# A change to a kernel

A Trainium2 kernel in Tile. Each change is traced through the code before it is run; then its result is given, and at the end why.

## The kernel

This version passes the check below. Parts that the changes do not touch are left out, as marked.

~~~python
from collections import deque
from contextlib import ExitStack
import concourse.bass as bass
import concourse.tile as tile
from concourse import mybir
from concourse.masks import make_identity
from concourse._compat import with_exitstack
F32 = mybir.dt.float32
F32R = mybir.dt.float32r
I32 = mybir.dt.int32
AF = mybir.ActivationFunctionType
ALU = mybir.AluOpType
AX = mybir.AxisListType
PSUM = bass.MemoryType.PSUM
P = 128
C = 128
EPS = 1e-5
BLK = 512
NT = BLK // P
IMG = 64
DI = 64
NST = 16
DH = 32
NH = 4
NE = 8
ATT_SCALE = 1.0 / (128.0**0.5)
SCORE_MAX = 50.0
VALUE_MAX = 1e12
@with_exitstack
def conv_mamba_attn_moe_kernel(ctx: ExitStack, tc: tile.TileContext, t: dict):
    nc = tc.nc
    x, out = t["x"], t["out"]
    B, _, L = x.shape
    NB = L // BLK
    NTILE = L // P
    ROWS = BLK // IMG
    const = ctx.enter_context(tc.tile_pool(name="const", bufs=1))
    small = ctx.enter_context(tc.tile_pool(name="small", bufs=4))
    dram = ctx.enter_context(tc.tile_pool(name="dram", bufs=2, space=bass.MemoryType.DRAM))
    tsave = dram.tile([B, P, NTILE * C], F32, name="tsave", bufs=1)
    setup = ExitStack()
    scratch = setup.enter_context(tc.tile_pool(name="scratch", bufs=1))
    def load(name, shape=None, src=None, eng=nc.sync, pool=const):
        src = t[name] if src is None else src
        w = pool.tile(list(shape or src.shape), F32, name=f"w_{name}")
        eng.dma_start(out=w, in_=src)
        return w
    ident = const.tile([P, P], F32, name="ident")
    make_identity(nc, ident)
    ones = const.tile([1, P], F32, name="ones")
    nc.gpsimd.memset(ones, 1.0)
    mhalf = const.tile([P, NT], F32, name="mhalf")
    nc.gpsimd.memset(mhalf, -0.5)
    rev = const.tile([P, NE], F32, name="rev")
# ... lines 55 to 69 left out
    taps = const.tile([P, 9, P], F32, name="taps")
    for k in range(9):
        nc.vector.tensor_scalar_mul(taps[:, k, :], ident, fc1w[:, k : k + 1])
    inxc = const.tile([P, 2, P], F32, name="inxc")
# ... lines 74 to 76 left out
    amat = const.tile([P, NST], F32, name="amat")
    nc.scalar.activation(amat, alog, AF.Exp)
    nc.vector.tensor_scalar_mul(amat, amat, -1.0)
    wdt = const.tile([P, P], F32, name="wdt")
    crow = const.tile([P, C], F32, name="crow")
    general = const.tile([1, 1], I32, name="general")
    with (
        tc.tile_pool(name="bound", bufs=1) as bd,
        tc.tile_pool(name="ps_w", bufs=2, space=PSUM) as ps_w,
    ):
        pw = ps_w.tile([P, P], F32, name="pw")
        nc.tensor.matmul(pw, lhsT=xdt, rhs=dtT, start=True, stop=True)
        nc.vector.tensor_copy(wdt, pw)
        pw = ps_w.tile([P, P], F32, name="pw")
        nc.tensor.matmul(pw[0:1, :], lhsT=bvc, rhs=wp, start=True, stop=True)
        crow1 = bd.tile([1, C], F32, name="crow1")
        nc.vector.tensor_add(crow1, pw[0:1, :], bp)
        pw = ps_w.tile([P, P], F32, name="pw")
        nc.tensor.matmul(pw, lhsT=ones, rhs=crow1, start=True, stop=True)
        nc.vector.tensor_copy(crow, pw)
        sq = bd.tile([P, 2 * NH + 1], F32, name="sq")
        nc.vector.memset(sq, 0.0)
        bsq = bd.tile([DH, 2 * NH], F32, name="bsq")
        for i, (w, bias) in enumerate(((wqn, bqn), (wkn, bkn))):
            for h in range(NH):
                r = slice(DH * h, DH * h + DH)
                pw = ps_w.tile([P, P], F32, name="pw")
                nc.tensor.matmul(pw[0:DH, 0:DH], lhsT=w[:, r], rhs=w[:, r], start=True, stop=True)
                g = bd.tile([DH, DH], F32, name="g", bufs=2)
                nc.vector.tensor_copy(g, pw[0:DH, 0:DH])
                pw = ps_w.tile([P, P], F32, name="pw")
# ... lines 108 to 114 left out
        g = bd.tile([P, C], F32, name="gv")
        nc.vector.tensor_mul(g, wv, wv)
        nc.vector.tensor_reduce(sq[:, 2 * NH : 2 * NH + 1], g, AX.X, ALU.add)
        col1 = bd.tile([P, 1], F32, name="col1")
        nc.vector.memset(col1, 1.0)
        pw = ps_w.tile([P, P], F32, name="pw")
        nc.tensor.matmul(pw[0:1, 0 : 2 * NH + 1], lhsT=col1, rhs=sq, start=True, stop=True)
        norm = bd.tile([1, 2 * NH + 1], F32, name="norm")
        nc.vector.tensor_copy(norm, pw[0:1, 0 : 2 * NH + 1])
        pw = ps_w.tile([P, P], F32, name="pw")
        nc.tensor.matmul(pw[0:1, 0 : 2 * NH], lhsT=col1[0:DH, :], rhs=bsq, start=True, stop=True)
        bnorm = bd.tile([1, 2 * NH], F32, name="bnorm")
        nc.vector.tensor_copy(bnorm, pw[0:1, 0 : 2 * NH])
        power = bd.tile([1, 4 * NH], F32, name="power")
        nc.gpsimd.memset(power[:, 0 : 2 * NH], 0.125)
        nc.gpsimd.memset(power[:, 2 * NH :], 0.5)
        wn = bd.tile([1, 2 * NH], F32, name="wn")
        nc.gpsimd.tensor_tensor(wn, norm[:, 0 : 2 * NH], power[:, 0 : 2 * NH], ALU.pow)
        nc.gpsimd.tensor_tensor(bnorm, bnorm, power[:, 2 * NH :], ALU.pow)
        most = bd.tile([1, 2 * NH], F32, name="most")
        nc.vector.scalar_tensor_tensor(most, wn, 1.001 * float(C) ** 0.5, bnorm, ALU.mult, ALU.add)
        score = bd.tile([1, NH], F32, name="score")
        nc.vector.tensor_mul(score, most[:, 0:NH], most[:, NH:])
        fine = bd.tile([1, NH + 1], F32, name="fine")
# ... lines 139 to 142 left out
        ok = bd.tile([1, 1], F32, name="ok")
# ... lines 144 to 147 left out
    def any_scores(whole, tok):
        wq, wk, bq, bk, bv, bp = (load(k, pool=whole) for k in ("wq", "wk", "bq", "bk", "bv", "bp"))
        def normalised(src, psum):
            st = small.tile([P, NT, 6], F32, name="st")
            mv = small.tile([P, NT, 2], F32, name="mv")
# ... lines 153 to 156 left out
            rs = small.tile([P, NT], F32, name="rs")
            nc.gpsimd.tensor_scalar_add(rs, mv[:, :, 1], EPS)
            nc.gpsimd.tensor_tensor(rs, rs, mhalf, ALU.pow)
            xt = tok.tile([P, NT, C], F32, name="xt")
# ... lines 161 to 165 left out
        def transposed(src, psum):
            ps = psum.tile([P, BLK], F32, tag="work", name="ps_t")
            for j in range(NT):
                nc.tensor.transpose(ps[:, j * P : (j + 1) * P], src[:, j, :], ident)
            return ps
        def summed(ps, terms):
            for i, (lhsT, rhs) in enumerate(terms):
                nc.tensor.matmul(ps, lhsT=lhsT, rhs=rhs, start=i == 0, stop=i == len(terms) - 1)
        def experts(o, t_tok, xf, lg):
            if True:
                with (
                    tc.tile_pool(name="moe", bufs=2) as moe,
                    tc.tile_pool(name="ps_ex", bufs=2, space=PSUM) as ps_ex,
                    tc.tile_pool(name="ps_moe", bufs=2, space=PSUM) as psum,
                ):
                    wide = [P, NTILE, NE]
                    def routed(name, last=NE):
                        return moe.tile([P, NTILE, last], F32, name=name, bufs=1)
# ... lines 184 to 192 left out
                    def largest(src, tag):
                        top, f, pick = routed(f"top{tag}", 1), routed(f"f{tag}", 1), routed(f"pick{tag}")
                        nc.vector.tensor_reduce(top, src, AX.X, ALU.max)
                        nc.vector.tensor_tensor(pick, src, top.to_broadcast(wide), ALU.is_equal)
                        nc.vector.tensor_mul(pick, pick, revb)
                        nc.vector.tensor_reduce(f, pick, AX.X, ALU.max)
                        nc.vector.tensor_tensor(pick, pick, f.to_broadcast(wide), ALU.is_equal)
                        return top, pick
# ... lines 201 to 210 left out
                    for i in range(NB):
                        for j in range(NT):
                            k = NT * i + j
                            ex = ps_ex.tile([P, NE, C], F32, name="ex")
# ... lines 215 to 226 left out
                        ps = psum.tile([P, BLK], F32, tag="work", name="ps_p")
# ... lines 228 to 231 left out
                        prT = moe.tile([NE, BLK], F32, name="prT")
                        nc.scalar.copy(prT, ps[0:NE, :])
                        ps = psum.tile([P, BLK], F32, tag="work", name="ps_f")
                        nc.tensor.matmul(ps, lhsT=eb8, rhs=prT, start=True, stop=False)
# ... lines 236 to 240 left out
                        res = moe.tile([P, BLK], F32, name="res")
                        nc.scalar.copy(res, ps)
                        nc.sync.dma_start(out=o[:, i * BLK : (i + 1) * BLK], in_=res)
        def layer1_any(o, t_tok, xa):
            with ExitStack() as es:
                att = es.enter_context(tc.tile_pool(name="att", bufs=1))
                qT = [att.tile([P, L], F32, name=f"qT{hp}") for hp in range(2)]
                kT = [att.tile([P, L], F32, name=f"kT{hp}") for hp in range(2)]
                v = att.tile([P, NTILE, NH, 2 * DH], F32, name="v")
                nc.gpsimd.memset(v[:, :, :, DH:], 1.0)
                lg = att.tile([P, NTILE, NE], F32, name="lg")
                with tc.tile_pool(name="ps_qkv", bufs=4, space=PSUM) as psum:
                    for i in range(NB):
                        s = slice(i * BLK, (i + 1) * BLK)
                        for hp in range(2):
                            for dst, w, bias in ((qT, wq, bq), (kT, wk, bk)):
                                ps = psum.tile([P, BLK], F32, tag="work", name="ps_qk")
# ... lines 258 to 261 left out
                        ps = psum.tile([P, NT, NH, DH], F32, tag="work", name="ps_v")
# ... lines 263 to 268 left out
                xf = whole.tile([P, L], F32, tag="xcm", name="xf")
                with (
                    tc.tile_pool(name="sm", bufs=2) as sm,
                    tc.tile_pool(name="ps_sc", bufs=3, space=PSUM) as ps_sc,
                    tc.tile_pool(name="ps_av", bufs=1, space=PSUM) as ps_av,
                    tc.tile_pool(name="ps_att", bufs=1, space=PSUM) as psum,
                ):
                    def row_max(qb):
                        mx = sm.tile([P, NH, NT, NB], F32, name="mx")
                        for hp in range(2):
                            for j in range(NT):
                                k = NT * qb + j
                                for kb in range(NB):
                                    sc = ps_sc.tile([P, 2, BLK], F32, tag="sc", name="sc1")
# ... lines 283 to 293 left out
                        neg = sm.tile([P, NH, NT], F32, name="neg")
                        nc.vector.tensor_reduce(neg, mx, AX.X, ALU.max, negate=True)
                        for h in range(NH):
                            r = 64 * (h % 2) + DH
                            ps = psum.tile([P, BLK], F32, tag="work", name="ps_m")
# ... lines 299 to 306 left out
                    def attended(qb, sums):
                        s = slice(qb * BLK, (qb + 1) * BLK)
                        for hp in range(2):
                            av = ps_av.tile([P, BLK], F32, name="av")
                            for k in range(NTILE):
                                sc = ps_sc.tile([P, 2, BLK], F32, tag="sc", name="sc2")
# ... lines 313 to 318 left out
                                pT = sm.tile([P, 2, BLK], F32, name="pT")
# ... lines 320 to 326 left out
                            avs = sm.tile([P, BLK], F32, name=f"avs{hp}")
                            nc.scalar.copy(avs, av)
                            sums.append(avs)
                    def closed(qb, sums):
                        ao = tok.tile([P, NT, NH, DH], F32, name="ao", bufs=1)
                        for j in range(NT):
                            ps = psum.tile([P, NH, 2 * DH], F32, tag="work", name="ps_a")
# ... lines 334 to 338 left out
                            rden = small.tile([P, NH, 1], F32, name="rden")
# ... lines 340 to 343 left out
                        aT = sm.tile([P, BLK], F32, name="aT", bufs=1)
                        nc.scalar.copy(aT, transposed(ao.rearrange("p j h d -> p j (h d)"), psum))
                        ps = psum.tile([P, NT, C], F32, tag="work", name="ps_o")
                        for j in range(NT):
                            summed(ps[:, j, :], [(aT[:, j * P : (j + 1) * P], wp), (ones, bp)])
                        tt = t_tok[:, NT * qb : NT * (qb + 1), :]
                        nc.vector.tensor_add(tt, ps, tt)
                        nc.scalar.copy(xf[:, qb * BLK : (qb + 1) * BLK], normalised(tt, psum))
                        ps = psum.tile([P, NT, NE], F32, tag="work", name="ps_r")
                        for j in range(NT):
# ... lines 354 to 362 left out
                    for _ in row_max(0):
                        pass
                    for qb in range(NB):
                        ahead = row_max(qb + 1) if qb + 1 < NB else iter(())
                        sums = []
                        for _ in attended(qb, sums):
                            next(ahead, None)
                        for _ in ahead:
                            pass
# ... lines 372 to 375 left out
    def queued(ins):
        e = ins.ins.engine
        if e in last:
            tc.add_manual_dep(
                ins.ins, last[e],
                mybir.DependencyInfo(mybir.DependencyClass.NoSync, mybir.DependencyReason.DATA),
                reason="order",
            )
        last[e] = ins.ins.name
        return ins
    class Queue:
        def __init__(self, engine):
            self.engine = engine
        def __getattr__(self, name):
            op = getattr(self.engine, name)
            return lambda *args, **kw: queued(op(*args, **kw))
# ... lines 392 to 394 left out
    def mm(out, lhsT, rhs, start=True, stop=True):
        tensor.matmul(out, lhsT=lhsT, rhs=rhs, start=start, stop=stop)
    def summed(ps, terms):
        for i, (lhsT, rhs) in enumerate(terms):
            mm(ps, lhsT, rhs, i == 0, i == len(terms) - 1)
    outgoing = []
    def send(out, in_, slots=1):
        outgoing.append([slots, out, in_])
    def flush():
        for entry in outgoing:
            entry[0] -= 1
            if entry[0] == 0:
                sync.dma_start(out=entry[1], in_=entry[2])
        outgoing[:] = [entry for entry in outgoing if entry[0]]
    main = ExitStack()
    def pool(name, bufs=1, space=None):
        return main.enter_context(
            tc.tile_pool(name=name, bufs=bufs, **({} if space is None else {"space": space}))
        )
# ... lines 414 to 416 left out
    def work(lane, shape=None):
        return ps_work.tile(shape or [P, BLK], F32, tag=f"work{lane}", name=f"ps_{lane}")
    def tmp(lane, name, shape=None):
        return side.tile(shape or [P, BLK], F32, tag=f"tmp{lane}", name=name, bufs=4)
    def transposed(lane, src):
        ps = work(lane)
        for j in range(NT):
            tensor.transpose(ps[:, j * P : (j + 1) * P], src[:, j, :], ident)
        return ps
    def by_tile(src):
        return src.rearrange("p (j c) -> p j c", c=P)
    def normalised(lane, src):
        st = small.tile([P, NT, 6], F32, name=f"st{lane}")
        mv = small.tile([P, NT, 2], F32, name=f"mv{lane}")
# ... lines 431 to 434 left out
        rs = small.tile([P, NT], F32, name=f"rs{lane}")
        vector.tensor_scalar_add(rs, mv[:, :, 1], EPS)
        shift = small.tile([P, NT], F32, name=f"shift{lane}")
# ... lines 438 to 452 left out
    IMAGE = "p (r w) -> p r w"
    def load_x(src, i, name):
        xs = side.tile([P, BLK], F32, tag="xs", name=name, bufs=4)
        sync.dma_start(out=xs, in_=src[:, i * BLK : (i + 1) * BLK])
        return xs
    def group_norm(b):
        gst = small.tile([P, NB, 6], F32, name="gst", bufs=1)
        ahead = [load_x(x[b], i, "xg") for i in range(2)]
        yield
        yield
        for i in range(0, NB, 2):
            now = ahead
            if i + 2 < NB:
                ahead = [load_x(x[b], i + 2 + u, "xg") for u in range(2)]
            yield
# ... lines 468 to 470 left out
        gmv = small.tile([P, 2], F32, name="gmv", bufs=1)
# ... lines 472 to 475 left out
        gm = small.tile([P, 1], F32, name="gm", bufs=2)
        vector.tensor_copy(gm, ps[:, 0:1])
        gd = small.tile([P, 1], F32, name="gd", bufs=1)
        vector.tensor_sub(gd, gmv[:, 0:1], gm)
        gv = small.tile([P, 1], F32, name="gv", bufs=1)
# ... lines 481 to 485 left out
        gr = small.tile([P, 1], F32, name="gr", bufs=2)
# ... lines 487 to 490 left out
    def first_norm(b, i, lane):
# ... lines 492 to 503 left out
        y0 = mix.tile([P, ROWS + 2, IMG + 2], F32, name="y0", bufs=4)
# ... lines 505 to 510 left out
        else:
# ... lines 512 to 515 left out
            gpsimd.tensor_copy(y0[:, 0, inner], above[:, ROWS, inner])
        if i == NB - 1:
            gpsimd.memset(y0[:, ROWS + 1, inner], 0.0)
        y0_of[b, i] = y0
        yield
    def y0_rows(b, i, dr=1, dc=1):
        return y0_of[b, i][:, dr : dr + ROWS, dc : dc + IMG]
    def conv(b, i):
# ... lines 524 to 526 left out
        def tap(k):
            y0 = y0_rows(b, i, k // 3, k % 3)
            w = fc1w[:, k : k + 1]
            if b == 0:
                mm(hr, taps[:, k, :], y0, k == 0, k == 8)
            elif k == 0:
                vector.tensor_scalar(hr, y0, w, fc1b, ALU.mult, ALU.add)
            else:
                vector.scalar_tensor_tensor(hr, y0, w, hr, ALU.mult, ALU.add)
# ... lines 536 to 568 left out
        xn = mix.tile([P, 3 + BLK], F32, name="xn", bufs=3)
# ... lines 570 to 575 left out
        pairs = mix.tile([P, 2, 2 + BLK], F32, name="pairs")
# ... lines 577 to 586 left out
    def inputs(b, i, p):
# ... lines 588 to 598 left out
        xin = mix.tile([P, BLK], F32, name="xin", bufs=2)
        scalar.activation(xin, ps, AF.Silu, bias=cb)
        zs = mix.tile([P, BLK], F32, name="zs", bufs=4)
# ... lines 602 to 609 left out
        bc = tmp("Y", "bc")[0:DI, :]
        scalar.copy(bc, pb[0:DI, :])
        bcd = dram.tile([2, NST, 2 * BLK], F32, name="bcd", bufs=4)
        send(bcd.rearrange("c n (k q) -> (c n k) q", k=2), bc)
# ... lines 614 to 618 left out
        delta = mix.tile([P, BLK], F32, name="delta", bufs=2)
# ... lines 620 to 622 left out
        du = mix.tile([P, BLK], F32, name="du", bufs=2)
# ... lines 624 to 632 left out
    states = [mix.tile([P, 2, NST], F32, name=f"state{k}") for k in range(2)]
    def fetched(b, i, p, n):
        bcd = in_of[b, i, p][4]
        w = mix.tile([P, 2, BLK], F32, name="rows", bufs=4)
        sync.dma_start(
            out=w.rearrange("p k q -> p (k q)"),
            in_=bcd[:, n, :][None].to_broadcast([DI, 2, 2 * BLK]),
        )
        return w
    def decayed(b, i, p, n):
        da = mix.tile([P, BLK], F32, name="da", bufs=3)
        scalar.activation(da, in_of[b, i, p][2], AF.Exp, scale=amat[:, n : n + 1])
        return da
    def driven(b, i, p, n, w):
        du = in_of[b, i, p][3]
        h = mix.tile([P, BLK], F32, name="h", bufs=3)
        vector.tensor_mul(h, w[:, 0, :], du)
        return h
    def scan(b, i, p, n, w, da, h):
        vector.tensor_tensor_scan(
            out=h, data0=da, data1=h, initial=0.0 if i == 0 else states[b % 2][:, p, n : n + 1],
            op0=ALU.mult, op1=ALU.add,
        )
        hc = mix.tile([P, BLK], F32, name="hc", bufs=5)
        vector.tensor_mul(hc, w[:, 1, :], h)
        return hc
    def scanned(b, i, p, y):
        xin, zs, delta, du, bcd = in_of.pop((b, i, p))
        vector.scalar_tensor_tensor(xin, xin, dsk, y, ALU.mult, ALU.add)
        gpsimd.tensor_mul(zs, xin, zs)
        gated[b, i, p] = zs
    def turned_on(y, term, first, last):
        for j in range(NT):
            s = slice(j * P, (j + 1) * P)
            tensor.matmul(
                y[:, s], lhsT=term[:, s], rhs=ident, start=first and j == 0,
                stop=last and j == NT - 1, is_transpose=True,
            )
    def summed_up(b, i, p, y):
        scanned(b, i, p, y)
        done.add(("scan", b, i, p))
        if p == 1:
            lanes["X"].appendleft((("closed", b, i), closed(b, i), []))
    def turned_back(b, i, p, yT):
        y = ps_y.tile([P, BLK], F32, name="y")
        for j in range(NT):
            tensor.transpose(y[:, j * P : (j + 1) * P], yT[:, j * P : (j + 1) * P], ident)
        summed_up(b, i, p, y)
    vst = side.tile([P, NH, NT, 2 * DH], F32, name="vst")
    gpsimd.memset(vst[:, :, :, DH:], 1.0)
    def closed(b, i):
        if i == 0:
            kqv[b] = [], [], [], dram.tile([P, NTILE * C], F32, name="td", bufs=3)
        kd, qd, vd, td = kqv[b]
        j, u = divmod(i, 2)
        if u == 0:
            kd.append(dram.tile([P, 2, 2 * BLK], F32, name=f"kd{j}"))
            qd.append(dram.tile([P, 2, 2, 2 * BLK], F32, name=f"qd{j}"))
            vd.append(dram.tile([NH, 2, P, NT * 2 * DH], F32, name=f"vd{j}"))
# ... lines 692 to 727 left out
        tt = side.tile([P, NT, C], F32, name="tt")
# ... lines 729 to 736 left out
        xa = tmp("X", "xa")
        scalar.copy(xa, ps)
        yield
        for d, w, bias in ((kd, wkn, bkn), (qd, wqn, bqn)):
# ... lines 741 to 743 left out
            hi = side.tile([P, BLK], F32R, name="hi", bufs=2)
            vector.tensor_scalar(hi, ps, bias, None, ALU.add)
            lo = side.tile([P, BLK], F32R, name="lo", bufs=2)
# ... lines 747 to 763 left out
    STEP = 2
    def queries(b, qp, h):
        qs = att.tile([P, 2 * BLK], F32R, name="qs", bufs=2)
        src = kqv[b][1][qp][DH * h : DH * h + DH].rearrange("d a r l -> (d a r) l")
        sync.dma_start(out=qs.bitcast(F32), in_=src)
        return qs
    def keys(b, h, k, u, n):
        ks = att.tile([P, 2 * BLK], F32R, name="ks", bufs=3)
        src = kqv[b][0][k][DH * h : DH * h + DH].rearrange("d a l -> (d a) l")
        src = src[:, u * BLK : (u + n) * BLK]
        sync.dma_start(
            out=ks[:, : n * BLK].bitcast(F32),
            in_=src[:, None, :].to_broadcast([2 * DH, 2, n * BLK]),
        )
        return ks
    def values(b, h, k, u, n):
        v = att.tile([P, 2, NT, 2 * DH], F32, name="v", bufs=3)
        sync.dma_start(
            out=v[:, :n].rearrange("p i j d -> p i (j d)"),
            in_=kqv[b][2][k][h, u : u + n].rearrange("i p q -> p i q"),
        )
        return v
    RUNS = (
# ... lines 787 to 789 left out
    def ready(b, part):
        last = max(2 * part[0] + 1, 2 * part[2] + part[3] + part[4] - 1)
        return all(("closed", b, i) in done for i in range(last + 1))
    def attention(b):
        seen, parts = {}, []
        for q, lo, hi in RUNS:
# ... lines 796 to 798 left out
            for h in range(NH):
                for k0, k1 in zip(cuts, cuts[1:]):
                    parts.append((
                        q, h, k0 // 2, k0 % 2, k1 - k0, k0 == lo, k1 == hi, known > 0,
                        seen[q] == NB,
                    ))
        assert all(n == NB for n in seen.values())
        def load(part, qs=None):
            q, h, k, u, n = part[:5]
            if qs is None:
                qs = queries(b, q, h)
            return qs, keys(b, h, k, u, n), values(b, h, k, u, n)
        prev = None
        ahead = None
        for at, part in enumerate(parts):
            q, h, k, _, n, first, last, more, final = part
            if ahead is None:
                while not ready(b, part):
# ... lines 817 to 822 left out
            for g in range(0, NT * n, STEP):
                if g == 0 and last:
                    prev = None
                    if more:
                        prev = att.tile([P, BLK], F32, name="prev", bufs=2)
                        sync.dma_start(out=prev, in_=partial.pop((b, q, h)))
                if g >= NT * n - 3 * STEP and ahead is None and at + 1 < len(parts):
                    nxt = parts[at + 1]
                    if ready(b, nxt):
                        ahead = load(nxt, qs if nxt[:2] == (q, h) and not nxt[5] else None)
                pTs = []
                for j in range(g, g + STEP):
                    sc = ps_sc.tile([P, 2, BLK], F32, name="sc")
# ... lines 836 to 840 left out
                    pT = att.tile([P, 2, BLK], F32, name="pT", bufs=4)
                    scalar.activation(pT, sc, AF.Exp, scale=ATT_SCALE)
                    pTs.append((v[:, j // NT, j % NT, :], pT))
                yield (
                    b, q, h, pTs, first and g == 0, last and g + STEP == NT * n, prev, final,
                )
    sums, partial, total, inverse, later = [None], {}, {}, {}, deque()
    def weighted(group):
        b, q, h, pTs, first, last, prev, final = group
        if first:
            sums[0] = ps_av.tile([P, BLK], F32, name="av")
        av = sums[0]
        for k, (v, pT) in enumerate(pTs):
            for u in range(2):
                mm(
                    av[64 * u : 64 * u + 2 * DH, :], v, pT[:, u, :],
                    first and k == 0, last and k == STEP - 1,
                )
        if last:
            avs = att.tile([P, BLK], F32, name="avs", bufs=2)
            scalar.copy(avs, av)
            if prev is not None:
                gpsimd.tensor_add(avs, avs, prev)
            if not final:
                partial[b, q, h] = dram.tile([P, BLK], F32, name=f"avd{q}{h}")
                send(partial[b, q, h], avs, 3)
                return
            if h == 0:
                total[b, q] = dram.tile([2, 2, NH, DH, BLK], F32, name=f"total{q}")
            d = total[b, q]
            send(d[:, :, h].rearrange("u k r q -> (u k) r q"), avs, 3)
            if h == NH - 1:
                work_left = inverted(b, q)
                later.extend((slot + n, work_left) for n in (4, 6, 8))
    def inverted(b, q):
        den = small.tile([P, 2 * NH * BLK // P], F32, name="den", bufs=1)
        n = den.shape[1]
        for u in range(2):
            sync.dma_start(
                out=den[DI * u : DI * u + DI, :],
                in_=total[b, q][u, 1, :, 0].rearrange("h (a n) -> h a n", n=n),
            )
        yield
        vector.reciprocal(den, den)
        inverse[b, q] = d = dram.tile([2, NH, BLK], F32, name="inverse", bufs=4)
        send(d.rearrange("u h (a n) -> (u h a) n", n=n), den)
        yield
        for u in range(2):
            lanes["X"].append((
                ("out", b, 2 * q + u), lambda lane, i=2 * q + u: finished(b, i, lane), [],
            ))
        yield
    def finished(b, qb, lane):
        q, u = divmod(qb, 2)
        td = kqv[b][3]
        s = slice(qb * BLK, (qb + 1) * BLK)
        acc = side.tile([P, NT, C], F32, name="acc", bufs=2)
        aT, inv = tmp(lane, "aT"), tmp(lane, "inv")
        sync.dma_start(out=aT, in_=total[b, q][u, 0].rearrange("h d q -> (h d) q"))
        sync.dma_start(
            out=inv, in_=inverse[b, q][u][:, None, :].to_broadcast([NH, DH, BLK])
        )
        sync.dma_start(out=acc.rearrange("p j c -> p (j c)"), in_=td[:, s])
        yield
        yield
        yield
        vector.tensor_mul(aT, aT, inv)
        yield
        ps = work(lane, [P, NT, C])
        for j in range(NT):
            mm(ps[:, j, :], aT[:, j * P : (j + 1) * P], wp)
        yield
        vector.tensor_add(acc, ps, acc)
        xt = yield from normalised(lane, acc)
        ps = transposed(lane, xt)
        yield
        xf = tmp(lane, "xf")
        scalar.copy(xf, ps)
        yield
        ps = work(lane, [P, NT, NE])
        for j in range(NT):
            mm(ps[:, j, :], xf[:, j * P : (j + 1) * P], rw)
        wide = [P, NT, NE]
        def routed(name, n=NE):
            return small.tile([P, NT, n], F32, name=f"{name}{lane}", bufs=1)
        yield
        pr = routed("pr")
        vector.tensor_add(pr, ps, rb[:, None, :].to_broadcast(wide))
        m = routed("m", 1)
        vector.tensor_reduce(m, pr, AX.X, ALU.max)
        vector.tensor_sub(pr, pr, m.to_broadcast(wide))
        yield
        yield
        scalar.activation(pr, pr, AF.Exp)
        yield
        yield
        revb = rev[:, None, :].to_broadcast(wide)
        def largest(src, tag):
            top, f, pick = routed(f"top{tag}", 1), routed(f"f{tag}", 1), routed(f"pick{tag}")
            vector.tensor_reduce(top, src, AX.X, ALU.max)
            vector.tensor_tensor(pick, src, top.to_broadcast(wide), ALU.is_equal)
            vector.tensor_mul(pick, pick, revb)
            vector.tensor_reduce(f, pick, AX.X, ALU.max)
            vector.tensor_tensor(pick, pick, f.to_broadcast(wide), ALU.is_equal)
            return top, pick
        top1, pick1 = largest(pr, 1)
        rest = routed("rest")
        vector.scalar_tensor_tensor(rest, pick1, -2.0, pr, ALU.mult, ALU.add)
        top2, pick2 = largest(rest, 2)
        vector.tensor_add(pick1, pick1, pick2)
        vector.tensor_mul(pr, pr, pick1)
        vector.tensor_add(top1, top1, top2)
        vector.reciprocal(top1, top1)
        vector.tensor_mul(pr, pr, top1.to_broadcast(wide))
        yield
        ps = work(lane)
        for j in range(NT):
            tensor.transpose(ps[0:NE, j * P : (j + 1) * P], pr[:, j, :], ident)
        yield
        prT = tmp(lane, "prT")[0:NE, :]
        scalar.copy(prT, ps[0:NE, :])
        shares = dram.tile([NE, BLK], F32, name=f"shares{lane}")
        send(shares, prT)
        yield
        def share(e):
            if lane == "X":
                w = side.tile([P, 2, BLK], F32, name="share", bufs=3)
            else:
                w = mix.tile([P, 2, BLK], F32, tag="rows", name="share", bufs=4)
            sync.dma_start(
                out=w.rearrange("p k q -> p (k q)"),
                in_=shares[e : e + 2].rearrange("e q -> (e q)")[None].to_broadcast([P, 2 * BLK]),
            )
            return w
        ps = work(lane)
        mm(ps, eb8, prT, True, False)
        for j in range(NT):
            mm(ps[:, j * P : (j + 1) * P], acc[:, j, :], ident, False, j == NT - 1)
        yield
        res = tmp(lane, "res")
        scalar.copy(res, ps)
        yield
        ahead = deque(share(e) for e in (0, 2))
        yield
        yield
        for e in range(0, NE, 2):
            if e + 4 < NE:
                ahead.append(share(e + 4))
            yield
            w = ahead.popleft()
            if e:
                vector.tensor_add(res, res, ps)
            vector.tensor_mul(w, w, xf[:, None, :].to_broadcast([P, 2, BLK]))
            yield
            ps = work(lane)
            for u in range(2):
                mm(ps, ew[:, e + u, :], w[:, u, :], u == 0, u == 1)
        yield
        vector.tensor_add(res, res, ps)
        send(out[b][:, s], res, 2)
        yield
    lanes, done, running = {"X": deque(), "Y": deque()}, set(), {}
    inside = {"X": False, "Y": False}
    def advance(lane, second):
        if inside[lane] != second:
            return False
        while True:
            if lane not in running:
                tasks = lanes[lane] if lanes[lane] or slot < len(units) else lanes["X"]
                if not tasks or not all(k in done for k in tasks[0][2]):
                    return False
                if (
                    tasks[0][0][0] == "out" and slot < len(units) + 4
                    and not 2 <= slot % (2 * NST) < NST + 2
                ):
                    return False
                key, stages, _ = tasks.popleft()
                running[lane] = key, stages(lane) if callable(stages) else stages
            key, stages = running[lane]
            try:
                next(stages)
                inside[lane] = not second
                return True
            except StopIteration:
                assert not second
                done.add(key)
                del running[lane]
    def until(key):
        while key not in done:
            flush()
            count = len(done)
            moved = [
                advance(*half) for half in (("X", True), ("Y", False), ("Y", True), ("X", False))
            ]
            assert any(moved) or len(done) > count, key
    blocks = [(b, i) for b in range(B) for i in range(NB)]
    def before(k, n):
        return [("freed", *blocks[k - n])] if k >= n else []
    X, Y = lanes["X"], lanes["Y"]
    def upper(k):
        b, i = blocks[k]
        if i == 0:
            Y.append((("group", b), group_norm(b), []))
        if k != 1:
            Y.append((("y0", b, i), first_norm(b, i, "Y"), before(k, 4)))
    X.append((("y0", *blocks[1]), first_norm(*blocks[1], "X"), [("y0", *blocks[0])]))
    for k in range(-2, len(blocks)):
        if 0 <= k:
            b, i = blocks[k]
            Y.append((("in", b, i, 1), inputs(b, i, 1), [("scan", *blocks[k - 1], 1)] if k else []))
        if k + 2 < len(blocks):
            b, i = blocks[k + 2]
            if k + 2 == 0 or i > 0:
                upper(k + 2)
        if 0 <= k + 1 < len(blocks):
            b, i = blocks[k + 1]
            below = [("y0", b, i + 1)] if i < NB - 1 else []
            Y.append((("xn", b, i), conv(b, i), before(k + 1, 3) + below))
            Y.append((
                ("in", b, i, 0), inputs(b, i, 0),
                before(k + 1, 2) + ([("scan", *blocks[k], 0)] if k >= 0 else []),
            ))
        if 0 < k + 2 < len(blocks) and blocks[k + 2][1] == 0:
            upper(k + 2)
    left = [None]
    def attention_groups():
        for b in range(B):
            yield from attention(b)
        left.clear()
    groups = attention_groups()
    units = [(b, i, p, n) for b, i in blocks for p in range(2) for n in range(NST)]
    ALONE = NB // 2 * 2 * NST
    rows, decays, old, due, closing = {}, {}, None, deque(), deque()
    y_of, waiting, slot = {}, None, 0
    while slot < len(units) or due or closing or waiting or left or later or lanes["X"] or running:
        flush()
        for ahead in range(slot if slot == 0 else slot + 3, min(slot + 4, len(units))):
            until(("in", *units[ahead][:3]))
            rows[ahead] = fetched(*units[ahead])
        if old:
            (b, i, p, n), h = old
            if i < NB - 1:
                scalar.copy(states[b % 2][:, p, n : n + 1], h[:, BLK - 1 : BLK])
            old = None
        for ahead in range(slot if slot == 0 else slot + 2, min(slot + 3, len(units))):
            decays[ahead] = decayed(*units[ahead])
        group = next(groups, None)
        unit = units[slot] if slot < len(units) else None
        if unit:
            w = rows.pop(slot)
            h = driven(*unit, w)
        advance("X", True)
        if unit:
            hc = scan(*unit, w, decays.pop(slot), h)
            old = unit, h
            late = slot >= ALONE and unit[3] == 0
            due.append((slot + 1 + late, unit, hc, unit[3] == 0))
        advance("Y", False)
        while closing and closing[0][0] <= slot:
            turned_back(*closing.popleft()[1:])
        while due and due[0][0] <= slot:
            at, unit, term, first = due.popleft()
            b, i, p, n = unit
            if first:
                y_of[b, i, p] = ps_y.tile([P, BLK], F32, name="y")
            y, ends = y_of[b, i, p], n == NST - 1
            if at <= ALONE:
                mm(y, ident, term, first, ends)
                if ends:
                    summed_up(b, i, p, y_of.pop((b, i, p)))
            else:
                turned_on(y, term, first, ends)
                if ends:
                    yT = mix.tile([P, BLK], F32, name="yT")
                    scalar.copy(yT, y_of.pop((b, i, p)))
                    closing.append((slot + 1, b, i, p, yT))
        advance("Y", True)
        if waiting:
            weighted(waiting)
        waiting = group
        advance("X", False)
        while later and later[0][0] <= slot:
            next(later.popleft()[1])
        slot += 1
    while outgoing:
        flush()
    main.close()
    with tc.If(nc.values_load(general[0:1, 0:1]) > 0):
        again = ExitStack()
        whole = again.enter_context(tc.tile_pool(name="whole", bufs=1))
        tok = again.enter_context(tc.tile_pool(name="tok", bufs=2))
        layer1_any, anew = any_scores(whole, tok)
        with tc.For_i(0, B, 1) as b:
            t_tok = whole.tile([P, NTILE, C], F32, name="t_tok")
            xa = whole.tile([P, L], F32, tag="xcm", name="xa")
            nc.sync.dma_start(
                out=t_tok.rearrange("p k c -> p (k c)"),
                in_=tsave[bass.ds(b, 1)].rearrange("o p q -> (o p) q"),
            )
            with tc.tile_pool(name="ps_again", bufs=4, space=PSUM) as psum:
                for i in range(NB):
                    ps = anew(t_tok[:, NT * i : NT * (i + 1), :], psum)
                    nc.scalar.copy(xa[:, i * BLK : (i + 1) * BLK], ps)
            layer1_any(out[bass.ds(b, 1)].rearrange("o p q -> (o p) q"), t_tok, xa)
        again.close()
def _laid_out(i):
    import numpy as np
    f = {k: np.asarray(a) for k, a in i.items()}
    c0 = {k[len("L0_conv_") :]: a for k, a in f.items() if k.startswith("L0_conv_")}
    def col(a):
        return a.reshape(-1, 1)
    def row(a):
        return a.reshape(1, -1)
    def twice(a):
        return np.repeat(a, 2, axis=0)
    z = np.zeros((P, P), np.float32)
    inx, inz = z.copy(), z.copy()
    wout = np.zeros((P, 2, P), np.float32)
    wbc = np.zeros((P, 2, NST, 2), np.float32)
    xdt, dtT = np.zeros((4, P), np.float32), np.zeros((4, P), np.float32)
    for c in range(2):
        d = slice(c, P, 2)
        for p in range(2):
            s = slice(64 * p + 32 * c, 64 * p + 32 * c + 32)
            inx[s, d] = c0["in_proj_w"][:DI].T
            inz[s, d] = c0["in_proj_w"][DI:].T
            wout[d, p, s] = c0["out_proj_w"].T
        wbc[d, c] = c0["x_proj_w"][2:].reshape(2, NST, DI).transpose(2, 1, 0)
        xdt[2 * c : 2 * c + 2, d] = c0["x_proj_w"][:2]
        dtT[2 * c : 2 * c + 2, d] = c0["dt_proj_w"].T
    w = f["L1_attn_W_qkv"].reshape(C, NH, DH, 3)
    bw = f["L1_attn_b_qkv"].reshape(NH, DH, 3)
    wq, wk = np.zeros((C, 2, P), np.float32), np.zeros((C, 2, P), np.float32)
    bq, bk = np.zeros((P, 2), np.float32), np.zeros((P, 2), np.float32)
    for h in range(NH):
        s = slice(64 * (h % 2), 64 * (h % 2) + DH)
        wq[:, h // 2, s], wk[:, h // 2, s] = w[:, h, :, 0], w[:, h, :, 1]
        bq[s, h // 2], bk[s, h // 2] = bw[h, :, 0], bw[h, :, 1]
        bk[64 * (h % 2) + DH, h // 2] = 1.0
    x = f["x"]
    laid = {
        "x": x.reshape(x.shape[0], C, -1),
        "xtok": x.reshape(x.shape[0], C, -1, P).transpose(0, 3, 2, 1).reshape(x.shape[0], P, -1),
        "gmat": np.kron(np.eye(C // 4), np.full((4, 4), 0.25)).astype(np.float32),
        "lnw": col(c0["ln_w"]), "lnb": col(c0["ln_b"]),
        "lcw": col(c0["lc_ln_w"]), "lcb": col(c0["lc_ln_b"]),
        "fc1w": c0["lc_fc1_w"].reshape(C, 9), "fc1b": col(c0["lc_fc1_b"]),
        "fc2T": c0["lc_fc2_w"].T, "fc2b": col(c0["lc_fc2_b"]),
        "inx": inx, "inz": inz,
        "cw": twice(c0["conv1d_w"]).T,
        "cb": col(twice(c0["conv1d_b"])),
        "xdt": xdt, "dtT": dtT, "dtb": col(twice(c0["dt_proj_b"])),
        "wbc": wbc.reshape(P, -1), "alog": twice(c0["A_log"]),
        "dsk": col(twice(c0["D_skip"])), "wout": wout,
        "projT": c0["proj_w"].T, "projb": row(c0["proj_b"]), "skip": c0["skip_scale"],
        "wq": wq, "wk": wk, "wv": w[:, :, :, 2].reshape(C, C),
        "bq": bq, "bk": bk, "bv": row(bw[:, :, 2]),
        "wqn": w[:, :, :, 0].reshape(C, C), "wkn": w[:, :, :, 1].reshape(C, C),
        "bqn": col(bw[:, :, 0]), "bkn": col(bw[:, :, 1]), "bvc": col(bw[:, :, 2]),
        "wp": f["L1_attn_W_proj"], "bp": row(f["L1_attn_b_proj"]),
        "rw": f["L1_ffn_router_w"], "rb": f["L1_ffn_router_b"],
        "ew": f["L1_ffn_expert_w"].transpose(1, 0, 2), "eb8": f["L1_ffn_expert_b"],
    }
    return {k: np.ascontiguousarray(a) for k, a in laid.items()}
def kernel(**inputs):
    import concourse.bacc as bacc
    from concourse.bass_utils import run_bass_kernel_spmd
    laid = _laid_out(inputs)
    nc = bacc.Bacc("TRN2", target_bir_lowering=False, num_devices=1)
    t = {
        k: nc.dram_tensor(f"in_{k}", a.shape, mybir.dt.from_np(a.dtype), kind="ExternalInput").ap()
        for k, a in laid.items()
    }
    t["out"] = nc.dram_tensor("out", laid["x"].shape, F32, kind="ExternalOutput").ap()
    with tile.TileContext(nc) as tc:
        conv_mamba_attn_moe_kernel(tc, t)
    r = run_bass_kernel_spmd(nc, [{f"in_{k}": a for k, a in laid.items()}], core_ids=[0])
    return r.results[0]["out"].reshape(inputs["x"].shape)
~~~

## The check

Each version is built for the chip and then run in the instruction-level simulator with its race detector on. The run must end, and the outputs must be finite and agree with the reference within bounds. A version can fail by a data race, a semaphore race, a deadlock, NaN or inf, wrong values, a read of memory that it has not written, or a refusal by the build. The simulator fills memory that was never written with NaN and refuses most reads of bytes that still belong to an earlier tile. Tile gives a tile its slot at its first write; tiles of one tag take their slots in the order in which the code first writes them, while other ready work may be reordered; a deadlock over slots is found when the kernel is built.

## Change 1, to the kernel above

~~~diff
--- before.py
+++ after.py
@@ -1070,29 +1070,23 @@
     groups = attention_groups()
     units = [(b, i, p, n) for b, i in blocks for p in range(2) for n in range(NST)]
     ALONE = NB // 2 * 2 * NST
-    rows, decays, old, due, closing = {}, {}, None, deque(), deque()
+    rows, decays, due, closing = {}, {}, deque(), deque()
     y_of, waiting, slot = {}, None, 0
     while slot < len(units) or due or closing or waiting or left or later or lanes["X"] or running:
         flush()
         for ahead in range(slot if slot == 0 else slot + 3, min(slot + 4, len(units))):
             until(("in", *units[ahead][:3]))
             rows[ahead] = fetched(*units[ahead])
-        if old:
-            (b, i, p, n), h = old
-            if i < NB - 1:
-                scalar.copy(states[b % 2][:, p, n : n + 1], h[:, BLK - 1 : BLK])
-            old = None
         for ahead in range(slot if slot == 0 else slot + 2, min(slot + 3, len(units))):
             decays[ahead] = decayed(*units[ahead])
-        group = next(groups, None)
         unit = units[slot] if slot < len(units) else None
         if unit:
             w = rows.pop(slot)
             h = driven(*unit, w)
         advance("X", True)
+        group = next(groups, None)
         if unit:
             hc = scan(*unit, w, decays.pop(slot), h)
-            old = unit, h
             late = slot >= ALONE and unit[3] == 0
             due.append((slot + 1 + late, unit, hc, unit[3] == 0))
         advance("Y", False)
@@ -1115,6 +1109,9 @@
                     scalar.copy(yT, y_of.pop((b, i, p)))
                     closing.append((slot + 1, b, i, p, yT))
         advance("Y", True)
+        if unit and unit[1] < NB - 1:
+            b, i, p, n = unit
+            scalar.copy(states[b % 2][:, p, n : n + 1], h[:, BLK - 1 : BLK])
         if waiting:
             weighted(waiting)
         waiting = group
~~~

### Trace

1. The diff, hunk by hunk.
   - `old` leaves the initial tuple.
   - The block at the loop top that copied `h[:, BLK - 1 : BLK]` into `states[b % 2][:, p, n : n + 1]` one slot late is removed.
   - `group = next(groups, None)` moves from before `driven` to after `advance("X", True)`.
   - `old = unit, h` goes.
   - A ScalarE copy into `states` is added after `advance("Y", True)`, guarded by `unit[1] < NB - 1`. It touches pool tag `h` (bufs=3) and the two `states` tiles. No shape, bank or explicit semaphore changes.

2. Moved `next(groups)`: could `ready` now see a `closed` task whose `send` is still waiting in `outgoing`? `done.add(key)` in `advance` sits behind `assert not second`, so `advance("X", True)` never adds a block's `closed` key. Between the old and new places only `driven` and that call run. `ready` therefore gives the same answer in both, and the delay counts of `send` against `flush()` are unchanged. The interior of `attention` is partly left out, but its printed loads depend on the same `done`. Only issue order of score matmuls and exponentials against one X half-step shifts, and Tile tracks those tiles.

3. Lifetime of `h`: the copy now reads it in the slot that wrote it, before two more `h` tiles are first written. With `bufs=3` the slot is as safe as before. The ScalarE read after the VectorE scan is a tracked dependency. An fp32 SBUF-to-SBUF column copy is legal. The `queued` chain is in code order and the scan is earlier, so no cycle arises.

4. Are `unit` and `h` at the new place still a pair? Between `scan` and the copy stands
   `at, unit, term, first = due.popleft()`
   which rebinds `unit`. Nothing there rebinds `h`. The old code saved the pair in `old` before this loop.

5. First trips.
   - Slot 0: `due` gets `at`=1; nothing pops; `unit`=(0,0,0,0) and `h` is its own. Column 0 is right.
   - Slot 1: `due` holds at=1 and at=2. The first pops, so `unit`=(0,0,0,0) while `h` belongs to n=1. Column 0 is overwritten with the end state of n=1.
   - Slot 16: pops (0,0,0,15); column (p=0, n=15) gets the end of (p=1, n=0).
   - Slot 32: `unit`=(0,0,1,15), `h` from block 1.
   
   So early blocks carry finite but wrong states: `scan` at slot 32 takes `initial` from `states[0][:, 0, 0:1]`, holding n=1's value.

6. Middle trips, where `late` is true: `slot >= ALONE and unit[3] == 0`. Take s as such a slot with n=0.
   - Slot s: appended with `at`=s+2. The entry from s-1 (n=15, at=s) pops, so `unit`=units[s-1]; column 15 is written.
   - Slot s+1: `due` head has at=s+2, nothing pops; `unit`=units[s+1], n=1; column 1 is written.
   - Slot s+2: both s and s+1 pop; the last is n=1, so column 1 is written again, with the end of n=2.
   
   At no slot is `unit` equal to units[s] when the copy runs. Column n=0 is never written in the late phase.

7. Does any batch depend wholly on the late phase? `ALONE = NB // 2 * 2 * NST` is at most half of batch 0's `NB * 2 * NST` slots. Batch 1 begins at slot `NB * 32`, so every n=0 unit of it is late. B is not printed as a number, yet `conv` branches on `b == 0` and `states` is indexed by `b % 2`, which points to B of at least 2. In batch 1 `states[1]` is the target. At its first slot the popped unit is (0, NB-1, 1, 15), excluded by the guard. Nothing writes `states[1][:, 0, 0:1]` or `states[1][:, 1, 0:1]`; no printed memset covers `states`.

8. The reader: `scan` of unit (1,1,0,0) has i=1, so `initial=states[b % 2][:, p, n : n + 1]` reads `states[1][:, 0, 0:1]`. The tile itself has a slot, since column 1 is written before. The bytes of column 0 were never written under this tile: either NaN fill or leftovers of an earlier tile.

9. Last trips: after the units run out, `unit` is None at first, but popping `due` sets it to the last unit. Its i is NB-1, so the guard blocks the copy. Nothing further.

10. Weighing. Two consequences follow from the one rebinding. Batch 0 has shifted states, finite and noticed only at the final comparison. Batch 1 reads state columns nobody wrote, which is met while the simulation runs, on every schedule. The unwritten read is expected first; NaN spreading from it, or wrong values if B were 1, rank behind it.

Verdict before the run: it reads memory that it has not written, or goes out of bounds (chance of passing: 2 in 100).

### Result

The version read memory that it had not written, or went out of bounds.

~~~text
RuntimeError: Attempt to read data for sbuf tensor state1_331 (id: 73) accessed memory that's potentially conflicting with
  - w_inx_141 (line 45, id: 38)
~~~

## Trying a fix

Steps 4, 7 and 8 found this: the rebound `unit` leaves column 0 of `states[1]` unwritten. The message's `state1_331` (id 73) is that tile; `w_inx_141` (line 45, id 38) is the earlier owner. The copy must name `units[slot]`, the owner of `h`.

~~~diff
--- before.py
+++ after.py
@@ -1110,6 +1110,6 @@
                     closing.append((slot + 1, b, i, p, yT))
         advance("Y", True)
-        if unit and unit[1] < NB - 1:
-            b, i, p, n = unit
+        if slot < len(units) and units[slot][1] < NB - 1:
+            b, i, p, n = units[slot]
             scalar.copy(states[b % 2][:, p, n : n + 1], h[:, BLK - 1 : BLK])
         if waiting:
~~~

`slot` is raised only at the end of the trip, so `units[slot]` and `h` belong together, and every column is written 32 slots before its `scan` reads it. Past the last unit the first condition stops the copy. The copy still precedes the release of `h` under `bufs=3`. What remains is the new issue order of scores and ScalarE work, which could hide a slot deadlock in left-out lines; that seems unlikely. Chance of passing: 93 in 100.

The patched version passed the check.

The run confirms that the copy through `units[slot]` and the moved `next(groups)` pass together in the simulator; neither was tested alone, and the patched version was not run on a chip. The patch cures the fault: each column gets its own unit's end state. It adds no wait beyond the copy's own and gives up nothing of the change. The due loop still rebinds `unit`, but no printed line of the trip reads it afterwards.

## Why change 1 failed

Python's name binding decides the case, and it is read from the code: a name unpacked in a loop keeps the loop's last value after it. The refusal of the read is the checker's stated rule.

Before the change, `old = unit, h` saved the pair ahead of the due loop, and the copy of the next slot used that saved pair.

A chip would be harmed (not run): by the code, leftover bytes would seed the scan of batch 1, and batch 0 would carry wrong states.

The trace in hindsight. Step 4 found the rebinding, and steps 6 to 8 carried it to the unwritten columns of `states[1]`; these deciding steps hold. Recounting slots 0, 1, 16 and 32 and slots s, s+1 and s+2 gives the trace's numbers.

Step 7 inferred a batch 1 from `b % 2` and `b == 0`; a refused read of `state1` supports it. Step 8 left NaN fill or leftovers open; the message points to bytes that an earlier tile held. Step 2 rests partly on the left-out interior of `attention`; the patched version's pass, which keeps the moved `next(groups)`, supports it in the simulator.

The shifted states of batch 0 come from the same rebinding. By the code, the patched version does not have them.

To carry over. When a block is moved below a loop, list every name it reads and check whether the loop rebinds one; then count which indices the rebound name reaches, since a delayed queue can skip one index altogether.
